# A change to a kernel

A Trainium2 kernel in raw Bass. Each change is traced through the code before it is run; then its result is given, and at the end why.

## The kernel

This version passes the check below. Parts that the changes do not touch are left out, as marked.

~~~python
from contextlib import ExitStack
import numpy as np
import concourse.bass as bass
from concourse import mybir
ALU = mybir.AluOpType
ACT = mybir.ActivationFunctionType
AX = mybir.AxisListType
F32 = mybir.dt.float32
F16 = mybir.dt.float16
BF16 = mybir.dt.bfloat16
P = 128
C = 64
WS = 8
HEADS = 72
H = W = 112
J = H // 2
PIX = J * W
KH = H // 2
KW = W // 2 + 1
KP = KH // 2
FR = 2 * KW
FP = 128
ROWS = 4
CHUNKS = J // ROWS
N4 = ROWS * W
BANK = 512
GN_EPS = 1e-5
def above_zero(count):
    return not isinstance(count, int) or count > 0
class Count:
    def __init__(self):
        self.value = 0
    def next(self):
        self.value += 1
        return self.value
def constants():
# ... lines 37 to 63 left out
    return {k: np.ascontiguousarray(v, np.float32) for k, v in made.items()}
def pairs(eng, images, step):
    if images > 2:
        step(0)
    if images > 4:
        with eng.Fori(1, images // 2 - 1) as t:
            step(t)
def overlapped(eng, images, prep, conv, rest):
    def step(t):
        for odd in range(2):
            prep(2 * t + (2 + odd), odd)
            conv(2 * t + (1 + odd), 1 - odd)
            rest(2 * t + odd, odd)
    prep(0, 0)
    prep(1, 1)
    conv(0, 0)
    pairs(eng, images, step)
    conv(images - 1, 1)
    rest(images - 2, 0)
    rest(images - 1, 1)
def local_conv_and_forward_dft(nc, B, x, weight, alpha, cst, x1, xf):
    with ExitStack() as ctx:
        sb = lambda name, shape, dt=F32: ctx.enter_context(nc.sbuf_tensor("a_" + name, shape, dt))
        sem = lambda name: ctx.enter_context(nc.semaphore("a_" + name))
        ps = ctx.enter_context(nc.psum_tensor("a_ps", [P, 8, BANK], F32))
        xc = sb("xc", [P, 2, J, W])
        x1s = sb("x1s", [P, J, W])
        signs = sb("signs", [P, 2, J + 1, W + 2], BF16)
        xh = sb("xh", [P, C, W])
        yw = sb("yw", [P, 2, KH, C])
        freq = sb("freq", [P, KP, FP])
        wraw = sb("wraw", [C, C, 9])
        wpos = sb("wpos", [C, C, 9])
        wtern = sb("wtern", [C, C, 9])
        wst = sb("wst", [P, 2, 3, 2, C], BF16)
        ident = sb("ident", [P, P])
        group = sb("group", [P, P])
        fh = sb("fh", [H, 2 * KH])
        fw = sb("fw", [W, 2, FR])
        alph = sb("alph", [P, 1])
        bn = sb("bn", [P, CHUNKS, 6])
        mv = sb("mv", [P, 2])
        stx = sb("stx", [P, 2, 2])
        sty = sb("sty", [P, 2, 2])
        negm = sb("negm", [P, 2])
        gst = sb("gst", [P, 4])
        rstd = sb("rstd", [P, 1])
# ... lines 111 to 113 left out
        w_tern = sem("w_tern")
        w_turned = sem("w_turned")
        w_put = sem("w_put")
        x_in = [sem("x_in0"), sem("x_in1")]
        x_stats = sem("x_stats")
        x_mean = sem("x_mean")
        neg_mean = sem("neg_mean")
        signed = sem("signed")
        conv_done = sem("conv_done")
        x1_done = sem("x1_done")
        x1_out = sem("x1_out")
        x1_stats = sem("x1_stats")
        x1_group = sem("x1_group")
        x1_var = sem("x1_var")
        x1_std = sem("x1_std")
        x1_rstd = sem("x1_rstd")
        xh_in = sem("xh_in")
        dft_done = sem("dft_done")
        dft_copied = sem("dft_copied")
        dc_done = sem("dc_done")
        freq_out = sem("freq_out")
        prep_at, conv_at, rest_at = sem("prep_at"), sem("conv_at"), sem("rest_at")
        GROUPS = C // 4 + KP // 4
        block = ctx.enter_context(nc.Block())
        @block.sync
        def _(sp):
            for dst, src in ((wraw[:], weight.rearrange("o c h w -> o c (h w)")), (ident[:], cst["ident"]),
                             (group[:], cst["group"]), (fh[:], cst["fwd_h"]),
                             (fw[:], cst["fwd_w"].rearrange("h (r f) -> h r f", r=2)),
                             (alph[0:C], alpha), (alph[C:P], alpha)):
                sp.dma_start(dst, src).then_inc(cst_in, 16)
            def load(n, odd):
                for half in range(2):
                    src = x[bass.ds(n, 1)].rearrange("b c (s j) w -> s (b c) j w", s=2)[half]
                    sp.dma_start(xc[C * half:C * half + C, odd], src).then_inc(x_in[odd], 16)
            def turn(n):
                sp.wait_ge(x1_out, 16 * (n + 1))
                sp.nop(nofuse=True)
                if above_zero(n):
                    sp.wait_ge(dft_done, n * GROUPS - (GROUPS - C // 4))
                    sp.nop(nofuse=True)
                for hp in range(2):
                    src = x1[bass.ds(n, 1)].rearrange("b hp c j w -> hp (b j) c w")[hp]
                    sp.dma_start(xh[J * hp:J * hp + J], src).then_inc(xh_in, 16)
            load(0, 0)
            load(1, 1)
            def step(t):
                for odd in range(2):
                    sp.wait_ge(x1_done, (2 * t + (odd + 1)) * CHUNKS)
                    sp.nop(nofuse=True)
                    load(2 * t + (2 + odd), odd)
                    turn(2 * t + odd)
            pairs(sp, B, step)
            turn(B - 2)
            turn(B - 1)
        @block.gpsimd
        def _(pool):
            pool.memset(signs[:], 0.0)
            pool.memset(freq[:], 0.0)
            pool.memset(wst[:], 0.0).then_inc(pads, 1)
            def store_x1(n):
                pool.wait_ge(x1_done, (n + 1) * CHUNKS)
                pool.nop(nofuse=True)
                dst = x1[bass.ds(n, 1)].rearrange("b hp c j w -> (b hp c) j w")
                pool.dma_start(dst, x1s[:]).then_inc(x1_out, 16)
            def store_freq(n):
                pool.wait_ge(dft_copied, (n + 1) * GROUPS)
                pool.nop(nofuse=True)
                pool.wait_ge(dc_done, n + 1)
                pool.nop(nofuse=True)
                dst = xf[:, :, bass.ds(n, 1)].rearrange("k p b f -> p k (b f)")
                pool.dma_start(dst, freq[:]).then_inc(freq_out, 16)
            overlapped(pool, B, lambda n, odd: None, lambda n, odd: store_x1(n), lambda n, odd: store_freq(n))
            pool.wait_ge(x1_out, 16 * B)
            pool.wait_ge(freq_out, 16 * B)
        @block.vector
        def _(dve):
            EDGE = 0.5493061443340549
            dve.wait_ge(cst_in, 16 * 7)
            dve.tensor_scalar(wpos[:], wraw[:], EDGE, None, ALU.is_gt).then_inc(w_tern, 1)
            dve.tensor_scalar(wtern[:], wraw[:], -EDGE, None, ALU.is_lt).then_inc(w_tern, 1)
            dve.wait_ge(w_tern, 2)
            dve.tensor_tensor(wtern[:], wpos[:], wtern[:], ALU.subtract).then_inc(w_tern, 1)
            dve.wait_ge(w_turned, 3)
            dve.wait_ge(pads, 1)
            for ky in range(3):
                for q in range(2):
                    pr, rp = divmod(ky + q, 2)
                    dve.tensor_copy(wst[C * rp:C * rp + C, pr, :, q, :],
                                    ps[0:C, ky, 0:3 * C].rearrange("c (k o) -> c k o", k=3)).then_inc(w_put, 1)
            def moments(st, at, before):
                dve.wait_ge(at, before + 1)
                dve.nop(nofuse=True)
                dve.bn_aggr(mv[:], bn[:]).then_inc(at, 1)
                dve.wait_ge(at, before + 2)
                dve.tensor_copy(st[:, 0:1], mv[:, 0:1])
                return dve.scalar_tensor_tensor(st[:, 1:2], mv[:, 0:1], mv[:, 0:1], mv[:, 1:2],
                                                ALU.mult, ALU.add)
            def prep(n, odd):
                dve.wait_ge(x_in[odd], 16 * (n + (2 - odd)))
                for c in range(CHUNKS):
                    ins = dve.bn_stats(bn[:, c], xc[:, odd, ROWS * c:ROWS * c + ROWS].rearrange("p a w -> p (a w)"))
                ins.then_inc(prep_at, 1)
                moments(stx[:, odd], prep_at, 2 * n).then_inc(x_stats, 1)
            def conv(n, odd):
                if above_zero(16 * n):
                    dve.wait_ge(x1_out, 16 * n)
                for c in range(CHUNKS):
                    half, at = divmod(ROWS * c, J // 2)
                    here = slice(C * half, C * half + C)
                    dve.wait_ge(conv_done, n * CHUNKS + (c + 1))
                    for hp in range(2):
                        rows = slice(C * hp, C * hp + C)
                        ins = dve.scalar_tensor_tensor(
                            x1s[rows, ROWS * c:ROWS * c + ROWS], ps[rows, c % 3, 0:N4].rearrange("p (a w) -> p a w", a=ROWS),
                            alph[rows], xc[here, odd, 2 * at + hp:2 * (at + ROWS):2], ALU.mult, ALU.add)
                    ins.then_inc(x1_done, 1)
                dve.wait_ge(x1_done, (n + 1) * CHUNKS)
                for c in range(CHUNKS):
                    ins = dve.bn_stats(bn[:, c], x1s[:, ROWS * c:ROWS * c + ROWS].rearrange("p a w -> p (a w)"))
                ins.then_inc(conv_at, 1)
                moments(sty[:, odd], conv_at, 2 * n).then_inc(x1_stats, 1)
            def rest(n, odd):
                dve.wait_ge(x1_group, n + 1)
                if above_zero(n):
                    dve.wait_ge(dc_done, n)
                dve.tensor_copy(gst[:, 0:2], ps[:, 7, 0:2]).then_inc(rest_at, 1)
                dve.wait_ge(rest_at, n * 3 + 1)
                dve.scalar_tensor_tensor(gst[:, 2:3], gst[:, 0:1], gst[:, 0:1], gst[:, 1:2],
                                         ALU.mult, ALU.subtract).then_inc(rest_at, 1)
                dve.wait_ge(rest_at, n * 3 + 2)
                if above_zero(n * GROUPS):
                    dve.wait_ge(dft_copied, n * GROUPS)
                dve.tensor_scalar(gst[:, 3:4], gst[:, 2:3], -1.0, GN_EPS, ALU.mult, ALU.add).then_inc(x1_var, 1)
                dve.wait_ge(x1_std, n + 1)
                dve.reciprocal(rstd[:], rstd[:]).then_inc(rest_at, 1)
                dve.wait_ge(rest_at, n * 3 + 3)
                dve.scalar_tensor_tensor(dc[:], gst[:, 0:1], -float(H), rstd[:], ALU.mult, ALU.mult).then_inc(x1_rstd, 1)
                dve.wait_ge(x1_rstd, n + 1)
                dve.wait_ge(dft_copied, n * GROUPS + (C // 4 + 1))
                dve.tensor_tensor(freq[0:C, 0, 0:1], freq[0:C, 0, 0:1], dc[0:C], ALU.add).then_inc(dc_done, 1)
            overlapped(dve, B, prep, conv, rest)
        @block.scalar
        def _(act):
            act.wait_ge(pads, 1)
            def prep(n, odd):
                act.wait_ge(x_mean, n + 1)
                act.activation(negm[:, odd:odd + 1], ps[:, 3, 0:1], ACT.Copy, scale=-1.0).then_inc(neg_mean, 1)
                act.wait_ge(neg_mean, n + 1)
                if above_zero((n - 1) * CHUNKS):
                    act.wait_ge(conv_done, (n - 1) * CHUNKS)
                for half in range(2):
                    here, at = slice(C * half, C * half + C), J // 2 * half
                    act.activation(signs[C:P, odd, at:at + J // 2, 1:W + 1], xc[here, odd, 0:J:2], ACT.Sign,
                                   bias=negm[here, odd:odd + 1]).then_inc(signed, 1)
                    act.activation(signs[0:C, odd, at + 1:at + 1 + J // 2, 1:W + 1], xc[here, odd, 1:J:2], ACT.Sign,
                                   bias=negm[here, odd:odd + 1]).then_inc(signed, 1)
            def rest(n, odd):
                for g in range(C // 4):
                    act.wait_ge(dft_done, n * GROUPS + (g + 1))
                    act.activation(yw[0:W, :, :, 4 * g:4 * g + 4].rearrange("w r k c -> w c k r"),
                                   ps[0:W, 4 + g % 3, 0:4 * H].rearrange("w (c k r) -> w c k r", c=4, r=2),
                                   ACT.Copy).then_inc(dft_copied, 1)
                act.wait_ge(x1_var, n + 1)
                act.activation(rstd[:], gst[:, 3:4], ACT.Sqrt).then_inc(x1_std, 1)
                act.wait_ge(x1_rstd, n + 1)
                if above_zero(16 * n):
                    act.wait_ge(freq_out, 16 * n)
                for g in range(KP // 4):
                    act.wait_ge(dft_done, n * GROUPS + (C // 4 + g + 1))
                    act.activation(freq[:, 4 * g:4 * g + 4, 0:FR],
                                   ps[:, 4 + (C // 4 + g) % 3, 0:4 * FR].rearrange("p (k f) -> p k f", k=4), ACT.Copy,
                                   scale=rstd[:]).then_inc(dft_copied, 1)
            overlapped(act, B, prep, lambda n, odd: None, rest)
        @block.tensor
        def _(pe):
            pe.wait_ge(w_tern, 3)
            for ky in range(3):
                for kx in range(3):
                    ins = pe.transpose(ps[0:C, ky, C * kx:C * kx + C], wtern[:, :, 3 * ky + kx], ident[0:C, 0:C])
                ins.then_inc(w_turned, 1)
            pe.wait_ge(w_put, 6)
            def prep(n, odd):
                pe.wait_ge(x_stats, n + 1)
                if above_zero(n):
                    pe.wait_ge(neg_mean, n)
                pe.matmul(ps[:, 3, 0:2], group[:], stx[:, odd], start=True, stop=True,
                          skip_group_check=True).then_inc(x_mean, 1)
            def conv(n, odd):
                pe.wait_ge(signed, 4 * (n + 1))
                for c in range(CHUNKS):
                    if above_zero(n * CHUNKS + max(c - 2, 0)):
                        pe.wait_ge(x1_done, n * CHUNKS + max(c - 2, 0))
                    for t in range(6):
                        pr, kx = divmod(t, 3)
                        ins = pe.matmul(ps[:, c % 3, 0:N4], wst[:, pr, kx].rearrange("p q o -> p (q o)"),
                                        signs[:, odd, ROWS * c + pr:ROWS * c + pr + ROWS, kx:kx + W],
                                        start=(t == 0), stop=(t == 5))
                    ins.then_inc(conv_done, 1)
            def rest(n, odd):
                pe.wait_ge(x1_stats, n + 1)
                if above_zero(n):
                    pe.wait_ge(x1_var, n)
                pe.matmul(ps[:, 7, 0:2], group[:], sty[:, odd], start=True, stop=True,
                          skip_group_check=True).then_inc(x1_group, 1)
                pe.wait_ge(xh_in, 32 * (n + 1))
                for g in range(C // 4):
                    if above_zero(n * GROUPS + max(g - 2, 0)):
                        pe.wait_ge(dft_copied, n * GROUPS + max(g - 2, 0))
                    for c in range(4):
                        ins = pe.matmul(ps[0:W, 4 + g % 3, H * c:H * c + H], xh[0:H, 4 * g + c], fh[:],
                                        start=(c == 0), stop=(c == 3), skip_group_check=True)
                    ins.then_inc(dft_done, 1)
                for g in range(KP // 4):
                    pe.wait_ge(dft_copied, n * GROUPS + (C // 4 if g == 0 else C // 4 + g - 2))
                    for k in range(4 * g, 4 * g + 4):
                        for r in range(2):
                            ins = pe.matmul(ps[:, 4 + (C // 4 + g) % 3, FR * (k % 4):FR * (k % 4) + FR],
                                            yw[0:W, r, 2 * k:2 * k + 2].rearrange("w k c -> w (k c)"), fw[:, r],
                                            start=(k % 4 == 0 and r == 0), stop=(k % 4 == 3 and r == 1),
                                            skip_group_check=True)
                    ins.then_inc(dft_done, 1)
            overlapped(pe, B, prep, conv, rest)
def mix_frequencies(nc, B, weight, xf, yf):
    with ExitStack() as ctx:
        sb = lambda name, shape, dt=F32: ctx.enter_context(nc.sbuf_tensor("b_" + name, shape, dt))
        sem = lambda name: ctx.enter_context(nc.semaphore("b_" + name))
        ps = ctx.enter_context(nc.psum_tensor("b_ps", [P, 8, BANK], F32))
# ... lines 342 to 351 left out
        PER = min(BANK // (2 * B), 8)
        GROUPS = -(-KW // PER)
        block = ctx.enter_context(nc.Block())
        @block.sync
        def _(sp):
            def load(k, odd):
                for half in range(2):
                    if above_zero((k - 1) * GROUPS):
                        sp.wait_ge(mixed[half], (k - 1) * GROUPS)
                        sp.nop(nofuse=True)
                src = weight.rearrange("c o (k two) w r -> two k c o w r", two=2)
                for half in range(2):
                    sp.dma_start(wt[C * half:C * half + C, odd],
                                 src[half, bass.ds(k, 1)].rearrange("k c o w r -> (k c) o (w r)")
                                 ).then_inc(loaded[odd], 16)
                sp.dma_start(xs[:, odd], xf[bass.ds(k, 1)].rearrange("k p b f -> (k p) (b f)")).then_inc(loaded[odd], 16)
            load(0, 0)
            load(1, 1)
            with sp.Fori(0, KP // 2 - 1) as t:
                for odd in range(2):
                    load(2 * t + (2 + odd), odd)
        @block.gpsimd
        def _(pool):
            pool.memset(ys[:], 0.0).then_inc(padded, 1)
            def store(k, odd):
                for half in range(2):
                    pool.wait_ge(copied[half], (k + 1) * GROUPS)
                    pool.nop(nofuse=True)
                pool.dma_start(yf[bass.ds(k, 1)].rearrange("k p b f -> (k p) (b f)"), ys[:, odd]
                               ).then_inc(stored[odd], 16)
            store(0, 0)
            store(1, 1)
            with pool.Fori(1, KP // 2) as t:
                for odd in range(2):
                    store(2 * t + odd, odd)
            for odd in range(2):
                pool.wait_ge(stored[odd], 16 * (KP // 2))
        def take(eng, copy, half, between):
            def body(k, odd):
                if above_zero(8 * (k - odd)):
                    eng.wait_ge(stored[odd], 8 * (k - odd))
                for g in range(GROUPS):
                    lo, hi = g * PER, min(g * PER + PER, KW)
                    eng.wait_ge(mixed[half], k * GROUPS + (g + 1))
                    copy(ys[C * half:C * half + C, odd, :, lo:hi].rearrange("p b w r -> p w b r"),
                         ps[C * half:C * half + C, 4 * half + g % 4, 0:2 * B * (hi - lo)].rearrange(
                             "p (w b r) -> p w b r", b=B, r=2)).then_inc(copied[half], 1)
                    if g == GROUPS // 2:
                        between(k, odd)
            def step(t):
                for odd in range(2):
                    body(2 * t + odd, odd)
            eng.wait_ge(padded, 1)
            step(0)
            with eng.Fori(1, KP // 2 - 1) as t:
                step(t)
            step(KP // 2 - 1)
        @block.scalar
        def _(act):
            take(act, lambda o, i: act.activation(o, i, ACT.Copy), 0, lambda k, odd: None)
        @block.vector
        def _(dve):
            def turn(k, odd):
                dve.wait_ge(loaded[odd], 24 * (k + (2 - odd)))
                for half in range(2):
                    if above_zero((k - 1) * GROUPS):
                        dve.wait_ge(mixed[half], (k - 1) * GROUPS)
                dve.tensor_scalar(xj[:, odd, :, 0:KW, 0], xs[:, odd, :, 0:KW, 1], -1.0, None, ALU.mult)
                dve.tensor_copy(xj[:, odd, :, 0:KW, 1], xs[:, odd, :, 0:KW, 0]).then_inc(turned, 1)
            turn(0, 0)
            turn_next = lambda k, odd: turn(k + 1, 1 - odd) if not isinstance(k, int) or k < KP - 1 else None
            take(dve, lambda o, i: dve.tensor_copy(o, i), 1, turn_next)
        @block.tensor
        def _(pe):
            def body(k, odd):
                pe.wait_ge(loaded[odd], 24 * (k + (2 - odd)))
                pe.wait_ge(turned, k + 1)
                for g in range(GROUPS):
                    lo, hi = g * PER, min(g * PER + PER, KW)
                    for half in range(2):
                        if above_zero(k * GROUPS + (g - 3)):
                            pe.wait_ge(copied[half], k * GROUPS + (g - 3))
                            pe.nop(nofuse=True)
                    for f in range(lo, hi):
                        at = 2 * B * (f - lo)
                        for r, src in ((0, xs), (1, xj)):
                            for half in range(2):
                                rows = slice(C * half, C * half + C)
                                ins = pe.matmul(ps[rows, 4 * half + g % 4, at:at + 2 * B], wt[rows, odd, :, f, r],
                                                src[rows, odd, :, f], start=(f == lo and r == 0),
                                                stop=(f == hi - 1 and r == 1), skip_group_check=True)
                                if f == hi - 1 and r == 1:
                                    ins.then_inc(mixed[half], 1)
            body(0, 0)
            body(1, 1)
            with pe.Fori(1, KP // 2) as t:
                for odd in range(2):
                    body(2 * t + odd, odd)
TOK = WS * WS
A7 = H // (2 * WS)
Q7 = W // (2 * WS)
QTOK = Q7 * 2 * TOK
QW = W // 4
PW = QW + 2
CROWS = 8
RING = 24
NQ = CROWS * QW
PRODUCTS = (("o", 0, 2), ("o", 2, 2), ("o", 1, 2), ("a", 1, 2), ("a", 0, 2), ("a", 2, 2), ("c", 1, 2), ("c", 0, 2),
            ("c", 2, 1))
CONV_BANKS = (0, 1, 6, 7)
GROUPS = 5
PLANE = {"c": 0, "o": 3, "a": 6}
E_AT, X0_AT, X2_AT, SLOTS = 9, 7, 13, 14
HALVES = 3
FIRST_TAP = [sum(taps for _, _, taps in PRODUCTS[:p]) for p in range(len(PRODUCTS))]
TAPS = sum(taps for _, _, taps in PRODUCTS)
CONV_MMS = TAPS * 4 * 3
NP = len(PRODUCTS)
ORDER = [(p, i) for p in range(NP) for i in range(12 * PRODUCTS[p][2])]
FIRST_ORDER = sorted(ORDER, key=lambda o: o[0] < NP - 1 and o[1] >= 3 * PRODUCTS[o[0]][2] or 2 * (o[0] == NP - 1))
NB, NT = HALVES, NP - HALVES
EARLY = 4
COPIED = (1, 4, 7, 10)
HALF_ROWS = ((slice(0, C), slice(C, P), 2), (slice(C, P), slice(0, C), 1))
NCH = 15
EPS = 1e-6
def prepare_weights(nc, args, cst, to):
    with ExitStack() as ctx:
        sb = lambda name, shape, dt=F32: ctx.enter_context(nc.sbuf_tensor("w_" + name, shape, dt))
        sem = lambda name: ctx.enter_context(nc.semaphore("w_" + name))
        ps = ctx.enter_context(nc.psum_tensor("w_ps", [P, 8, BANK], F32))
# ... lines 483 to 492 left out
        scale = sb("scale", [P, C])
# ... lines 494 to 502 left out
        LOADS = [
# ... lines 504 to 522 left out
        def _(sp):
            for dst, src in LOADS:
                if len(src.shape) == 1:
                    src = src.rearrange("(c i) -> c i", i=1)
                sp.dma_start(dst, src).then_inc(loaded, 16)
        @block.gpsimd
        def _(pool):
            pool.memset(to["wst"][:], 0.0).then_inc(cleared, 1)
        @block.scalar
        def _(act):
            done = Count()
            act.wait_ge(loaded, 16 * len(LOADS))
            act.activation(soft[:], scale[:], ACT.Abs).then_inc(act_at, 1)
            act.wait_ge(act_at, done.next())
            act.activation(soft[:], soft[:], ACT.Exp, scale=-1.0).then_inc(act_at, 1)
            act.wait_ge(act_at, done.next())
            act.activation(soft[:], soft[:], ACT.Ln, bias=1.0).then_inc(soft_done, 1)
        @block.tensor
        def _(pe):
            pe.wait_ge(loaded, 16 * len(LOADS))
            pe.transpose(ps[0:C, 7, 0:P], qkw[:], to["ident"][:])
            pe.transpose(ps[0:C, 7, P:P + C], vw[:], to["ident"][0:C, 0:C])
            pe.wait_ge(reordered, 1)
            pe.transpose(ps[0:C, 7, P + C:2 * P], pw_turned[:], to["ident"][0:C, 0:C]).then_inc(turned, 1)
            pe.wait_ge(scaled_up, 1)
            for ky in range(7):
                if ky >= 2:
                    pe.wait_ge(split, ky - 1)
                for t in range(TAPS):
                    ins = pe.transpose(ps[0:C, 3 * (ky % 2) + t // 8, C * (t % 8):C * (t % 8) + C],
                                       parts[:, :, ky, t], to["ident"][0:C, 0:C])
                ins.then_inc(turned, 1)
            pe.wait_ge(put, 1)
            pe.matmul(ps[0:C, 7, 0:1], to["wproj"][0:C], sbias[0:C], start=True, stop=True, skip_group_check=True)
            pe.matmul(ps[C:P, 7, 0:1], to["wproj"][0:C], sbias[0:C], start=True, stop=True, skip_group_check=True
                      ).then_inc(bias_sum, 1)
        @block.vector
        def _(dve):
# ... lines 561 to 567 left out
            dve.wait_ge(dve_at, done.next())
            dve.tensor_scalar(top[:], top[:], 1e-30, None, ALU.max).then_inc(dve_at, 1)
            dve.wait_ge(dve_at, done.next())
            dve.reciprocal(up[:], top[:]).then_inc(dve_at, 1)
            dve.wait_ge(dve_at, done.next())
            dve.tensor_scalar(to["unscale"][:], top[:], 1.0 / 256, None, ALU.mult)
            dve.tensor_scalar(conv_w[:], conv_w[:], up[:], 256.0, ALU.mult, ALU.mult).then_inc(dve_at, 1)
            dve.wait_ge(dve_at, done.next())
            h = conv_w[0:C].rearrange("o c (y x) -> o c y x", y=7)
# ... lines 577 to 589 left out
            dve.wait_ge(soft_done, 1)
            dve.scalar_tensor_tensor(soft[:], scale[:], 0.0, soft[:], ALU.max, ALU.add).then_inc(dve_at, 1)
            dve.wait_ge(dve_at, done.next())
            dve.reciprocal(inv_sc[:], soft[:]).then_inc(dve_at, 1)
            dve.wait_ge(dve_at, done.next())
            dve.tensor_tensor(qkvb[:, C:2 * C], qkvb[:, C:2 * C], pos[:], ALU.add).then_inc(dve_at, 1)
            dve.wait_ge(dve_at, done.next())
            for k in range(2):
# ... lines 598 to 618 left out
                    ins = dve.tensor_tensor(to["wst"][C * rp:C * rp + C, 1, pr, :, q], got, high, ALU.subtract)
# ... lines 620 to 623 left out
                        ins = dve.tensor_scalar(to["spread"][:, d], taps[:, t], stencil[:, d, t:t + 1], None, ALU.mult)
                    else:
                        ins = dve.scalar_tensor_tensor(to["spread"][:, d], taps[:, t], stencil[:, d, t:t + 1],
                                                       to["spread"][:, d], ALU.mult, ALU.add)
# ... lines 628 to 631 left out
PIECES = (14, 26, 38, 52, 72, 112, 188)
FIRST_PIECES = (0, 40, 0, 64, 0, 150, 188)
STAT_BANK = (4, 2)
def image_steps(eng, images, bring, both, last):
    def step(t):
        for odd in range(2):
            bring(2 * t + (1 + odd), 1 - odd)
            both(2 * t + (1 + odd), 1 - odd, True)
# ... lines 640 to 645 left out
def large_conv_and_attention(nc, B, args, cst, x1, yf, out):
    with ExitStack() as keep:
        sb = lambda name, shape, dt=F32: keep.enter_context(nc.sbuf_tensor("c_" + name, shape, dt))
# ... lines 649 to 653 left out
        wst = sb("wst", [P, 2, 4, TAPS, 2, C], F16)
# ... lines 655 to 661 left out
        spread = sb("spread", [P, WS, P])
# ... lines 663 to 666 left out
        sem = lambda name: keep.enter_context(nc.semaphore("c_" + name))
        ps = keep.enter_context(nc.psum_tensor("c_ps", [P, 8, BANK], F32))
# ... lines 669 to 679 left out
        st = sb("st", [P, 2])
        gst = sb("gst", [P, 4])
# ... lines 682 to 715 left out
        def pad_put(k):
            return tn[:, k % 2, PLANE["o"] + 1:SLOTS:X0_AT - PLANE["o"] - 1, :, 1:1 + QW]
        def pad_get(odd):
            return xr[:, odd].rearrange("p j (i r) -> p r j i", r=4)
        def x2_copy(i):
            return kvm[:].rearrange("p w q x -> p (w q x)")[:, N4 * (i % 2):N4 * (i % 2) + N4]
# ... lines 722 to 726 left out
        def _(sp):
            def load_ys(n):
                if above_zero(16 * n):
                    sp.wait_ge(s.c1_done, 16 * n)
                    sp.nop(nofuse=True)
                src = yf[:, :, bass.ds(n, 1)].rearrange("k (kp o) b f -> (k kp) o (b f)", kp=2)
                sp.dma_start(ys[0:KH], src).then_inc(s.ys_in, 16)
                sp.dma_start(ys[64:64 + KH, :, 0:FP - 1], src[:, :, 1:FP]).then_inc(s.ys_in, 16)
            def load_x1(n, odd, a):
                sp.dma_start(xr[:, odd, 8 * a:8 * a + 8],
                             x1[bass.ds(n, 1)].rearrange("b hp c j w -> (b hp c) j w")[:, 8 * a:8 * a + 8]
                             ).then_inc((x1_in if a < A7 - 1 else x1_end)[odd], 16)
            def load_next(t, odd, a):
                p = (odd + a) % 2
                sp.wait_ge(out_done[p], (A7 * t + ((A7 * odd + a - p) // 2 + 1)) * 32)
                sp.nop(nofuse=True)
                load_x1(2 * t + (2 + odd), odd, a)
            def store(t, odd, more):
                n = 2 * t + odd
                for a in range(A7):
                    sp.wait_ge(s.xo_done, n * A7 + (a + 1))
                    sp.nop(nofuse=True)
                    for hp in range(2):
                        dst = out[bass.ds(n, 1), :, 16 * a:16 * a + 16].rearrange(
                            "b c (j hp) w -> hp (b c) j w", hp=2)[hp]
                        sp.dma_start(dst, xr[C * hp:C * hp + C, odd, 8 * a:8 * a + 8]).then_inc(out_done[(odd + a) % 2], 16)
                    if more and a:
                        load_next(t, odd, a - 1)
                if more:
                    load_next(t, odd, A7 - 1)
            sp.wait_ge(s.zeros, 1)
            load_ys(0)
            for a in range(A7):
                load_x1(0, 0, a)
            load_ys(1)
            for a in range(A7):
                load_x1(1, 1, a)
            def step(t):
                for odd in range(2):
                    load_ys(2 * t + (2 + odd))
                    store(t, odd, True)
            pairs(sp, B, step)
            store(B // 2 - 1, 0, False)
            store(B // 2 - 1, 1, False)
            for p in range(2):
                sp.wait_ge(out_done[p], B // 2 * (A7 * 32))
# ... lines 773 to 967 left out
            def deviation(count):
                act.wait_ge(s.var_done, count + 1)
                act.activation(gst[:, 3:4], gst[:, 3:4], ACT.Sqrt).then_inc(s.std_done, 1)
# ... lines 971 to 1477 left out
def build(nc, a, cst, x1, xf, yf, out):
    B = a["x"].shape[0]
# ... lines 1480 to 1483 left out
def kernel(**inputs):
# ... lines 1485 to 1491 left out
    for name, a in inputs.items():
        arrays[f"in_{name}"] = a = _np.ascontiguousarray(a)
        args[name] = nc.dram_tensor(f"in_{name}", a.shape, f32, kind="ExternalInput").ap()
    for name, a in constants().items():
        arrays[f"cst_{name}"] = a
        cst[name] = nc.dram_tensor(f"cst_{name}", a.shape, f32, kind="ExternalInput").ap()
    B = inputs["x"].shape[0]
    x1 = nc.dram_tensor("x1", (B, 2, C, J, W), f32, kind="Internal").ap()
    xf = nc.dram_tensor("xf", (KP, P, B, FP), f32, kind="Internal").ap()
    yf = nc.dram_tensor("yf", (KP, P, B, FP), f32, kind="Internal").ap()
    out = nc.dram_tensor("out", (B, C, H, W), f32, kind="ExternalOutput").ap()
# ... lines 1503 to 1505 left out
~~~

## The check

Each version is built for the chip and then run in the instruction-level simulator with its race detector on. The run must end, and the outputs must be finite and agree with the reference within bounds. A version can fail by a data race, a semaphore race, a deadlock, NaN or inf, wrong values, a read of memory that it has not written, or a refusal by the build. The simulator fills memory that was never written with NaN and refuses most reads of bytes that still belong to an earlier tile. The race detector takes semaphore waits and drains, with what follows from them, as order. Queue order serves between TensorE's matmuls and transposes, except in the row-tile case below; on another engine it does not order a compute instruction's write after an earlier compute instruction's read, whatever the distance. It also counts as data races, when nothing orders them, two engines on one PSUM bank and 32-partition quadrant, reads included; two matmuls from different row tiles of one tiling mode into one bank and quadrant; and two Pool instructions in which different Q7 cores both read or both write the same 16 partitions, the cores being counted from each operand's start partition. A wait on an engine's compute instruction covers its earlier compute instructions. Most reads of SBUF or PSUM bytes last written under another tensor's name are refused, padding included.

## Change 1, to the kernel above

~~~diff
--- before.py
+++ after.py
@@ -68,19 +68,26 @@
     if images > 4:
         with eng.Fori(1, images // 2 - 1) as t:
             step(t)
-def overlapped(eng, images, prep, conv, rest):
-    def step(t):
+def staged(eng, images, prep, step):
+    def full(t):
         for odd in range(2):
-            prep(2 * t + (2 + odd), odd)
-            conv(2 * t + (1 + odd), 1 - odd)
-            rest(2 * t + odd, odd)
+            step(2 * t + odd, odd, True, True, True)
     prep(0, 0)
-    prep(1, 1)
-    conv(0, 0)
-    pairs(eng, images, step)
-    conv(images - 1, 1)
-    rest(images - 2, 0)
-    rest(images - 1, 1)
+    step(-2, 0, True, True, False)
+    step(-1, 1, True, True, False)
+    if images > 4:
+        full(0)
+    if images > 6:
+        with eng.Fori(1, images // 2 - 2) as t:
+            full(t)
+    step(images - 4, 0, True, True, True)
+    step(images - 3, 1, True, False, True)
+    step(images - 2, 0, False, False, True)
+    step(images - 1, 1, False, False, True)
+X_PARTS = (5, 6, 7, 8, 9)
+MEAN_AT = 11
+SIGNS_AT = (11, 12, 13, 13)
+VARIANCE_AT = 1
 def local_conv_and_forward_dft(nc, B, x, weight, alpha, cst, x1, xf):
     with ExitStack() as ctx:
         sb = lambda name, shape, dt=F32: ctx.enter_context(nc.sbuf_tensor("a_" + name, shape, dt))
@@ -89,11 +96,11 @@
         xc = sb("xc", [P, 2, J, W])
         x1s = sb("x1s", [P, J, W])
         signs = sb("signs", [P, 2, J + 1, W + 2], BF16)
-        xh = sb("xh", [P, C, W])
+        xh = sb("xh", [P, 2, C, W])
         yw = sb("yw", [P, 2, KH, C])
         freq = sb("freq", [P, KP, FP])
         wraw = sb("wraw", [C, C, 9])
-        wpos = sb("wpos", [C, C, 9])
+        wpos = x1s[0:C].rearrange("p j w -> p (j w)")[:, 0:9 * C].rearrange("p (c t) -> p c t", t=9)
         wtern = sb("wtern", [C, C, 9])
         wst = sb("wst", [P, 2, 3, 2, C], BF16)
         ident = sb("ident", [P, P])
@@ -101,7 +108,8 @@
         fh = sb("fh", [H, 2 * KH])
         fw = sb("fw", [W, 2, FR])
         alph = sb("alph", [P, 1])
-        bn = sb("bn", [P, CHUNKS, 6])
+        bnx = sb("bnx", [P, CHUNKS, 6])
+        bn1 = sb("bn1", [P, CHUNKS, 6])
         mv = sb("mv", [P, 2])
         stx = sb("stx", [P, 2, 2])
         sty = sb("sty", [P, 2, 2])
@@ -121,19 +129,20 @@
         signed = sem("signed")
         conv_done = sem("conv_done")
         x1_done = sem("x1_done")
-        x1_out = sem("x1_out")
+        x1_out = [sem("x1_out0"), sem("x1_out1")]
         x1_stats = sem("x1_stats")
         x1_group = sem("x1_group")
         x1_var = sem("x1_var")
         x1_std = sem("x1_std")
         x1_rstd = sem("x1_rstd")
-        xh_in = sem("xh_in")
+        xh_in = [sem("xh_in0"), sem("xh_in1")]
         dft_done = sem("dft_done")
         dft_copied = sem("dft_copied")
         dc_done = sem("dc_done")
         freq_out = sem("freq_out")
         prep_at, conv_at, rest_at = sem("prep_at"), sem("conv_at"), sem("rest_at")
         GROUPS = C // 4 + KP // 4
+        group_at = lambda c: range(GROUPS * c // CHUNKS, GROUPS * (c + 1) // CHUNKS)
         block = ctx.enter_context(nc.Block())
         @block.sync
         def _(sp):
@@ -146,15 +155,16 @@
                 for half in range(2):
                     src = x[bass.ds(n, 1)].rearrange("b c (s j) w -> s (b c) j w", s=2)[half]
                     sp.dma_start(xc[C * half:C * half + C, odd], src).then_inc(x_in[odd], 16)
-            def turn(n):
-                sp.wait_ge(x1_out, 16 * (n + 1))
-                sp.nop(nofuse=True)
-                if above_zero(n):
-                    sp.wait_ge(dft_done, n * GROUPS - (GROUPS - C // 4))
+            def turn(n, odd):
+                for half in range(2):
+                    sp.wait_ge(x1_out[half], 16 * (n + 1))
+                    sp.nop(nofuse=True)
+                if above_zero(n - 1):
+                    sp.wait_ge(dft_done, (n - 1) * GROUPS - (GROUPS - C // 4))
                     sp.nop(nofuse=True)
                 for hp in range(2):
                     src = x1[bass.ds(n, 1)].rearrange("b hp c j w -> hp (b j) c w")[hp]
-                    sp.dma_start(xh[J * hp:J * hp + J], src).then_inc(xh_in, 16)
+                    sp.dma_start(xh[J * hp:J * hp + J, odd], src).then_inc(xh_in[odd], 16)
             load(0, 0)
             load(1, 1)
             def step(t):
@@ -162,20 +172,22 @@
                     sp.wait_ge(x1_done, (2 * t + (odd + 1)) * CHUNKS)
                     sp.nop(nofuse=True)
                     load(2 * t + (2 + odd), odd)
-                    turn(2 * t + odd)
+                    turn(2 * t + odd, odd)
             pairs(sp, B, step)
-            turn(B - 2)
-            turn(B - 1)
+            turn(B - 2, 0)
+            turn(B - 1, 1)
         @block.gpsimd
         def _(pool):
             pool.memset(signs[:], 0.0)
             pool.memset(freq[:], 0.0)
             pool.memset(wst[:], 0.0).then_inc(pads, 1)
             def store_x1(n):
-                pool.wait_ge(x1_done, (n + 1) * CHUNKS)
-                pool.nop(nofuse=True)
                 dst = x1[bass.ds(n, 1)].rearrange("b hp c j w -> (b hp c) j w")
-                pool.dma_start(dst, x1s[:]).then_inc(x1_out, 16)
+                for half in range(2):
+                    rows = slice(J // 2 * half, J // 2 * half + J // 2)
+                    pool.wait_ge(x1_done, n * CHUNKS + CHUNKS // 2 * (half + 1))
+                    pool.nop(nofuse=True)
+                    pool.dma_start(dst[:, rows], x1s[:, rows]).then_inc(x1_out[half], 16)
             def store_freq(n):
                 pool.wait_ge(dft_copied, (n + 1) * GROUPS)
                 pool.nop(nofuse=True)
@@ -183,17 +195,23 @@
                 pool.nop(nofuse=True)
                 dst = xf[:, :, bass.ds(n, 1)].rearrange("k p b f -> p k (b f)")
                 pool.dma_start(dst, freq[:]).then_inc(freq_out, 16)
-            overlapped(pool, B, lambda n, odd: None, lambda n, odd: store_x1(n), lambda n, odd: store_freq(n))
-            pool.wait_ge(x1_out, 16 * B)
+            def step(n, odd, conv, prep, rest):
+                if conv:
+                    store_x1(n + 2)
+                if rest:
+                    store_freq(n)
+            staged(pool, B, lambda n, odd: None, step)
+            for half in range(2):
+                pool.wait_ge(x1_out[half], 16 * B)
             pool.wait_ge(freq_out, 16 * B)
         @block.vector
         def _(dve):
             EDGE = 0.5493061443340549
             dve.wait_ge(cst_in, 16 * 7)
-            dve.tensor_scalar(wpos[:], wraw[:], EDGE, None, ALU.is_gt).then_inc(w_tern, 1)
+            dve.tensor_scalar(wpos, wraw[:], EDGE, None, ALU.is_gt).then_inc(w_tern, 1)
             dve.tensor_scalar(wtern[:], wraw[:], -EDGE, None, ALU.is_lt).then_inc(w_tern, 1)
             dve.wait_ge(w_tern, 2)
-            dve.tensor_tensor(wtern[:], wpos[:], wtern[:], ALU.subtract).then_inc(w_tern, 1)
+            dve.tensor_tensor(wtern[:], wpos, wtern[:], ALU.subtract).then_inc(w_tern, 1)
             dve.wait_ge(w_turned, 3)
             dve.wait_ge(pads, 1)
             for ky in range(3):
@@ -201,7 +219,7 @@
                     pr, rp = divmod(ky + q, 2)
                     dve.tensor_copy(wst[C * rp:C * rp + C, pr, :, q, :],
                                     ps[0:C, ky, 0:3 * C].rearrange("c (k o) -> c k o", k=3)).then_inc(w_put, 1)
-            def moments(st, at, before):
+            def moments(bn, st, at, before):
                 dve.wait_ge(at, before + 1)
                 dve.nop(nofuse=True)
                 dve.bn_aggr(mv[:], bn[:]).then_inc(at, 1)
@@ -209,31 +227,34 @@
                 dve.tensor_copy(st[:, 0:1], mv[:, 0:1])
                 return dve.scalar_tensor_tensor(st[:, 1:2], mv[:, 0:1], mv[:, 0:1], mv[:, 1:2],
                                                 ALU.mult, ALU.add)
+            def x_part(n, odd, lo, hi):
+                if lo == 0:
+                    dve.wait_ge(x_in[odd], 16 * (n + (2 - odd)))
+                for c in range(lo, hi):
+                    ins = dve.bn_stats(bnx[:, c], xc[:, odd, ROWS * c:ROWS * c + ROWS].rearrange("p a w -> p (a w)"))
+                if hi == CHUNKS:
+                    ins.then_inc(prep_at, 1)
             def prep(n, odd):
-                dve.wait_ge(x_in[odd], 16 * (n + (2 - odd)))
-                for c in range(CHUNKS):
-                    ins = dve.bn_stats(bn[:, c], xc[:, odd, ROWS * c:ROWS * c + ROWS].rearrange("p a w -> p (a w)"))
-                ins.then_inc(prep_at, 1)
-                moments(stx[:, odd], prep_at, 2 * n).then_inc(x_stats, 1)
-            def conv(n, odd):
-                if above_zero(16 * n):
-                    dve.wait_ge(x1_out, 16 * n)
-                for c in range(CHUNKS):
-                    half, at = divmod(ROWS * c, J // 2)
-                    here = slice(C * half, C * half + C)
-                    dve.wait_ge(conv_done, n * CHUNKS + (c + 1))
-                    for hp in range(2):
-                        rows = slice(C * hp, C * hp + C)
-                        ins = dve.scalar_tensor_tensor(
-                            x1s[rows, ROWS * c:ROWS * c + ROWS], ps[rows, c % 3, 0:N4].rearrange("p (a w) -> p a w", a=ROWS),
-                            alph[rows], xc[here, odd, 2 * at + hp:2 * (at + ROWS):2], ALU.mult, ALU.add)
-                    ins.then_inc(x1_done, 1)
-                dve.wait_ge(x1_done, (n + 1) * CHUNKS)
-                for c in range(CHUNKS):
-                    ins = dve.bn_stats(bn[:, c], x1s[:, ROWS * c:ROWS * c + ROWS].rearrange("p a w -> p (a w)"))
-                ins.then_inc(conv_at, 1)
-                moments(sty[:, odd], conv_at, 2 * n).then_inc(x1_stats, 1)
-            def rest(n, odd):
+                x_part(n, odd, 0, CHUNKS)
+                moments(bnx, stx[:, odd], prep_at, 2 * n).then_inc(x_stats, 1)
+            def x1_part(n, c):
+                dve.wait_ge(x1_done, n * CHUNKS + (c + 1))
+                ins = dve.bn_stats(bn1[:, c], x1s[:, ROWS * c:ROWS * c + ROWS].rearrange("p a w -> p (a w)"))
+                if c == CHUNKS - 1:
+                    ins.then_inc(conv_at, 1)
+            def conv_part(n, odd, c):
+                half, at = divmod(ROWS * c, J // 2)
+                if c % (CHUNKS // 2) == 0 and above_zero(16 * n):
+                    dve.wait_ge(x1_out[half], 16 * n)
+                here = slice(C * half, C * half + C)
+                dve.wait_ge(conv_done, n * CHUNKS + (c + 1))
+                for hp in range(2):
+                    rows = slice(C * hp, C * hp + C)
+                    ins = dve.scalar_tensor_tensor(
+                        x1s[rows, ROWS * c:ROWS * c + ROWS], ps[rows, c % 3, 0:N4].rearrange("p (a w) -> p a w", a=ROWS),
+                        alph[rows], xc[here, odd, 2 * at + hp:2 * (at + ROWS):2], ALU.mult, ALU.add)
+                ins.then_inc(x1_done, 1)
+            def variance(n):
                 dve.wait_ge(x1_group, n + 1)
                 if above_zero(n):
                     dve.wait_ge(dc_done, n)
@@ -245,46 +266,86 @@
                 if above_zero(n * GROUPS):
                     dve.wait_ge(dft_copied, n * GROUPS)
                 dve.tensor_scalar(gst[:, 3:4], gst[:, 2:3], -1.0, GN_EPS, ALU.mult, ALU.add).then_inc(x1_var, 1)
+            def deviation(n):
                 dve.wait_ge(x1_std, n + 1)
                 dve.reciprocal(rstd[:], rstd[:]).then_inc(rest_at, 1)
                 dve.wait_ge(rest_at, n * 3 + 3)
                 dve.scalar_tensor_tensor(dc[:], gst[:, 0:1], -float(H), rstd[:], ALU.mult, ALU.mult).then_inc(x1_rstd, 1)
+            def center(n):
                 dve.wait_ge(x1_rstd, n + 1)
                 dve.wait_ge(dft_copied, n * GROUPS + (C // 4 + 1))
                 dve.tensor_tensor(freq[0:C, 0, 0:1], freq[0:C, 0, 0:1], dc[0:C], ALU.add).then_inc(dc_done, 1)
-            overlapped(dve, B, prep, conv, rest)
+            def step(n, odd, conv, prep, rest):
+                for c in range(CHUNKS):
+                    if conv:
+                        conv_part(n + 2, odd, c)
+                        if c:
+                            x1_part(n + 2, c - 1)
+                    if rest and c == VARIANCE_AT:
+                        variance(n)
+                    if rest and c == VARIANCE_AT + 2:
+                        deviation(n)
+                    if prep and c in X_PARTS:
+                        i = X_PARTS.index(c)
+                        x_part(n + 3, 1 - odd, 3 * i, min(3 * i + 3, CHUNKS))
+                        if c == X_PARTS[-1]:
+                            moments(bnx, stx[:, 1 - odd], prep_at, 2 * (n + 3)).then_inc(x_stats, 1)
+                if conv:
+                    x1_part(n + 2, CHUNKS - 1)
+                    if above_zero(n + 1):
+                        dve.wait_ge(x1_group, n + 1)
+                    moments(bn1, sty[:, odd], conv_at, 2 * (n + 2)).then_inc(x1_stats, 1)
+                if rest:
+                    center(n)
+            staged(dve, B, prep, step)
         @block.scalar
         def _(act):
             act.wait_ge(pads, 1)
-            def prep(n, odd):
+            def mean(n, odd):
                 act.wait_ge(x_mean, n + 1)
                 act.activation(negm[:, odd:odd + 1], ps[:, 3, 0:1], ACT.Copy, scale=-1.0).then_inc(neg_mean, 1)
-                act.wait_ge(neg_mean, n + 1)
-                if above_zero((n - 1) * CHUNKS):
-                    act.wait_ge(conv_done, (n - 1) * CHUNKS)
-                for half in range(2):
-                    here, at = slice(C * half, C * half + C), J // 2 * half
-                    act.activation(signs[C:P, odd, at:at + J // 2, 1:W + 1], xc[here, odd, 0:J:2], ACT.Sign,
-                                   bias=negm[here, odd:odd + 1]).then_inc(signed, 1)
-                    act.activation(signs[0:C, odd, at + 1:at + 1 + J // 2, 1:W + 1], xc[here, odd, 1:J:2], ACT.Sign,
-                                   bias=negm[here, odd:odd + 1]).then_inc(signed, 1)
-            def rest(n, odd):
-                for g in range(C // 4):
-                    act.wait_ge(dft_done, n * GROUPS + (g + 1))
+            def sign(n, odd, half, rp):
+                if half == rp == 0:
+                    act.wait_ge(neg_mean, n + 1)
+                    if above_zero((n - 1) * CHUNKS):
+                        act.wait_ge(conv_done, (n - 1) * CHUNKS)
+                here, at = slice(C * half, C * half + C), J // 2 * half
+                to, first = (slice(0, C), at + 1) if rp else (slice(C, P), at)
+                act.activation(signs[to, odd, first:first + J // 2, 1:W + 1], xc[here, odd, rp:J:2], ACT.Sign,
+                               bias=negm[here, odd:odd + 1]).then_inc(signed, 1)
+            def prep(n, odd):
+                mean(n, odd)
+                for i in range(4):
+                    sign(n, odd, i // 2, i % 2)
+            def take(n, g):
+                act.wait_ge(dft_done, n * GROUPS + (g + 1))
+                if g < C // 4:
                     act.activation(yw[0:W, :, :, 4 * g:4 * g + 4].rearrange("w r k c -> w c k r"),
                                    ps[0:W, 4 + g % 3, 0:4 * H].rearrange("w (c k r) -> w c k r", c=4, r=2),
                                    ACT.Copy).then_inc(dft_copied, 1)
-                act.wait_ge(x1_var, n + 1)
-                act.activation(rstd[:], gst[:, 3:4], ACT.Sqrt).then_inc(x1_std, 1)
-                act.wait_ge(x1_rstd, n + 1)
-                if above_zero(16 * n):
-                    act.wait_ge(freq_out, 16 * n)
-                for g in range(KP // 4):
-                    act.wait_ge(dft_done, n * GROUPS + (C // 4 + g + 1))
-                    act.activation(freq[:, 4 * g:4 * g + 4, 0:FR],
-                                   ps[:, 4 + (C // 4 + g) % 3, 0:4 * FR].rearrange("p (k f) -> p k f", k=4), ACT.Copy,
-                                   scale=rstd[:]).then_inc(dft_copied, 1)
-            overlapped(act, B, prep, lambda n, odd: None, rest)
+                    return
+                if g == C // 4:
+                    act.wait_ge(x1_rstd, n + 1)
+                    if above_zero(16 * n):
+                        act.wait_ge(freq_out, 16 * n)
+                g -= C // 4
+                act.activation(freq[:, 4 * g:4 * g + 4, 0:FR],
+                               ps[:, 4 + (C // 4 + g) % 3, 0:4 * FR].rearrange("p (k f) -> p k f", k=4), ACT.Copy,
+                               scale=rstd[:]).then_inc(dft_copied, 1)
+            def step(n, odd, conv, prep, rest):
+                for c in range(CHUNKS):
+                    if rest:
+                        for g in group_at(c):
+                            take(n, g)
+                        if c == VARIANCE_AT + 1:
+                            act.wait_ge(x1_var, n + 1)
+                            act.activation(rstd[:], gst[:, 3:4], ACT.Sqrt).then_inc(x1_std, 1)
+                    if prep and c == MEAN_AT:
+                        mean(n + 3, 1 - odd)
+                    for i in range(4):
+                        if prep and c == SIGNS_AT[i]:
+                            sign(n + 3, 1 - odd, i // 2, i % 2)
+            staged(act, B, prep, step)
         @block.tensor
         def _(pe):
             pe.wait_ge(w_tern, 3)
@@ -299,41 +360,53 @@
                     pe.wait_ge(neg_mean, n)
                 pe.matmul(ps[:, 3, 0:2], group[:], stx[:, odd], start=True, stop=True,
                           skip_group_check=True).then_inc(x_mean, 1)
-            def conv(n, odd):
-                pe.wait_ge(signed, 4 * (n + 1))
-                for c in range(CHUNKS):
-                    if above_zero(n * CHUNKS + max(c - 2, 0)):
-                        pe.wait_ge(x1_done, n * CHUNKS + max(c - 2, 0))
-                    for t in range(6):
-                        pr, kx = divmod(t, 3)
-                        ins = pe.matmul(ps[:, c % 3, 0:N4], wst[:, pr, kx].rearrange("p q o -> p (q o)"),
-                                        signs[:, odd, ROWS * c + pr:ROWS * c + pr + ROWS, kx:kx + W],
-                                        start=(t == 0), stop=(t == 5))
-                    ins.then_inc(conv_done, 1)
-            def rest(n, odd):
+            def conv_part(n, odd, c):
+                pe.wait_ge(signed, 4 * n + (2 if ROWS * (c + 1) < J // 2 else 4))
+                if above_zero(n * CHUNKS + max(c - 2, 0)):
+                    pe.wait_ge(x1_done, n * CHUNKS + max(c - 2, 0))
+                for t in range(6):
+                    pr, kx = divmod(t, 3)
+                    ins = pe.matmul(ps[:, c % 3, 0:N4], wst[:, pr, kx].rearrange("p q o -> p (q o)"),
+                                    signs[:, odd, ROWS * c + pr:ROWS * c + pr + ROWS, kx:kx + W],
+                                    start=(t == 0), stop=(t == 5))
+                ins.then_inc(conv_done, 1)
+            def spread(n, odd):
                 pe.wait_ge(x1_stats, n + 1)
                 if above_zero(n):
                     pe.wait_ge(x1_var, n)
                 pe.matmul(ps[:, 7, 0:2], group[:], sty[:, odd], start=True, stop=True,
                           skip_group_check=True).then_inc(x1_group, 1)
-                pe.wait_ge(xh_in, 32 * (n + 1))
-                for g in range(C // 4):
+            def dft(n, odd, g):
+                if g == 0:
+                    pe.wait_ge(xh_in[odd], 16 * (n + (2 - odd)))
+                if g < C // 4:
                     if above_zero(n * GROUPS + max(g - 2, 0)):
                         pe.wait_ge(dft_copied, n * GROUPS + max(g - 2, 0))
                     for c in range(4):
-                        ins = pe.matmul(ps[0:W, 4 + g % 3, H * c:H * c + H], xh[0:H, 4 * g + c], fh[:],
+                        ins = pe.matmul(ps[0:W, 4 + g % 3, H * c:H * c + H], xh[0:H, odd, 4 * g + c], fh[:],
                                         start=(c == 0), stop=(c == 3), skip_group_check=True)
-                    ins.then_inc(dft_done, 1)
-                for g in range(KP // 4):
-                    pe.wait_ge(dft_copied, n * GROUPS + (C // 4 if g == 0 else C // 4 + g - 2))
-                    for k in range(4 * g, 4 * g + 4):
+                else:
+                    pe.wait_ge(dft_copied, n * GROUPS + (g if g == C // 4 else g - 2))
+                    k0 = 4 * (g - C // 4)
+                    for k in range(k0, k0 + 4):
                         for r in range(2):
-                            ins = pe.matmul(ps[:, 4 + (C // 4 + g) % 3, FR * (k % 4):FR * (k % 4) + FR],
+                            ins = pe.matmul(ps[:, 4 + g % 3, FR * (k % 4):FR * (k % 4) + FR],
                                             yw[0:W, r, 2 * k:2 * k + 2].rearrange("w k c -> w (k c)"), fw[:, r],
                                             start=(k % 4 == 0 and r == 0), stop=(k % 4 == 3 and r == 1),
                                             skip_group_check=True)
-                    ins.then_inc(dft_done, 1)
-            overlapped(pe, B, prep, conv, rest)
+                ins.then_inc(dft_done, 1)
+            def step(n, odd, conv, prep_next, rest):
+                for c in range(CHUNKS):
+                    if conv:
+                        conv_part(n + 2, odd, c)
+                    if rest and c == 0:
+                        spread(n, odd)
+                    if rest:
+                        for g in group_at(c):
+                            dft(n, odd, g)
+                    if prep_next and c == MEAN_AT:
+                        prep(n + 3, 1 - odd)
+            staged(pe, B, prep, step)
 def mix_frequencies(nc, B, weight, xf, yf):
     with ExitStack() as ctx:
         sb = lambda name, shape, dt=F32: ctx.enter_context(nc.sbuf_tensor("b_" + name, shape, dt))
~~~

### Trace

1. Hunks in order.
   - `overlapped` becomes `staged`: a step at n does conv n+2, prep n+3, rest n.
   - `xh` gets two slots. `wpos` becomes a view of `x1s`. `bn` splits into `bnx` and `bn1`.
   - `x1_out` splits per half and `xh_in` per parity. `group_at` is new.
   - SP: `turn(n, odd)`, with its reuse wait one image later.
   - Pool: the x1 store is split into two row halves.
   - DVE: chunkwise `conv_part`, `x1_part`, `x_part`, plus `variance`, `deviation`, `center`.
   - ACT: `mean`, `sign`, `take`, interleaved. PE: `conv_part`, `spread`, `dft`, interleaved; the signed wait is split.

2. Is every image covered? B=4: prep 0; step(-2) conv 0, prep 1; step(-1) conv 1, prep 2; step(0) conv 2, prep 3, rest 0; step(1) conv 3, rest 1; then rest 2 and 3. B=8: `full(0)` gives 0,1, `Fori(1, 2)` gives 2,3, and the tail gives 4..7. Parities match. B is not printed; B=2 would repeat work, but the large `Fori` structure points to a larger batch.

3. Does it fit? Bytes per partition: xc 50176, x1s 25088, signs 25992, xh 57344, yw 28672, freq 14336, wraw and wtern 4608, wst 1536, ident and group 1024, fh 448, fw 912, bnx and bn1 672. The sum is 210808. Eight small tensors add 76, or 256 if each is padded to 32, giving about 211,100. The Trainium skill's SBUF page leaves about 208 KiB = 212992. It fits by less than 2 KB. A separate `wpos` of 2304 would not, so the view is what makes room. Lines 111 to 113 are left out; `dc` and some semaphores must be there.

4. `wpos` takes 576 of the 6272 floats in a row of `x1s`, partitions 0..63. Does the first `x1s` write race its read? The read is the `subtract`, incrementing `w_tern` to 3. PE waits `w_tern, 3` before the transposes, and DVE waits `w_turned, 3` before any conv. That is ordered, and the bytes keep one tensor name. Later reads of `x1s` follow full rewrites.

5. x1s reuse. Chunk 0 has half 0. Chunk 7 starts at row 28, so half 1. Both satisfy `c % 7 == 0` and wait `x1_out[half], 16 * n`. The store for half 0 waits n*14+7, for half 1 n*14+14, with rows 0..27 and 28..55. One store per semaphore is in flight, because DVE cannot produce the next half before the last store landed. What of DVE's own bn_stats reads, a write-after-read queue order does not cover? `x1_part(n, 13)` increments `conv_at`, and `moments` waits for it, covering all earlier DVE reads.

6. Statistics scratch. `bn1` is rewritten after `moments` waited `before + 2` on bn_aggr; the same holds for `bnx`. `mv` is shared: each `moments` waits for a bn_stats issued after the previous `moments`, so its mv readers are covered. `prep_at` and `conv_at` rise 2 per image, matching 2*(n+3) and 2*(n+2). X_PARTS slices are 0-3, 3-6, 6-9, 9-12, 12-14: all 14 chunks.

7. `sty[:, odd]` for image n+2 overwrites image n's, which PE's `spread(n)` reads. The wait `x1_group, n + 1` closes it. `stx[:, 1 - odd]` for n+3 overwrites n+1's; PE's mean matmul for n+1 precedes conv n+2, whose `conv_done` DVE has taken by chunk 9.

8. signs, first half. PE waits 4n+2 for c ≤ 5. Chunk 5 reads rows 20..24; half 0 wrote 0..27 above and 1..28 below. Chunk 6 reads up to row 28 and waits 4n+4. For reuse, sign(N) waits `conv_done, (N - 1) * CHUNKS`, so image N-2 is done. `negm` reuse by ACT: mean(n+3) waits `x_mean`, and that matmul follows PE chunk 11 of n+2, which waited for all signs of n+1.

9. xc reuse. SP waits `x1_done` for image n. That covers DVE's x_part and conv reads, and through conv_done and `signed` the ACT reads. `x_in` steps 32 per parity: n=0 waits 32, n=1 waits 32, n=2 waits 64.

10. xh reuse. `turn(2, 0)` waits dft_done ≥ 16, image 0's sixteen reading groups; turn(3) waits 39 = 23+16. Turns 0 and 1 need none. Both x1_out halves are waited before reading x1. `xh_in[odd]` uses the 32-per-parity formula.

11. DFT banks. group_at: c=0 {0}, c=1 {1,2}, c=2 {3}, c=9 {14,15}, c=10 {16,17}, c=13 {21,22}; all 23. Group g waits for g-2 copies, which frees bank 4+g%3. Group 16 waits 16 copies for yw, and group 17 waits only 15, but PE already passed 16. The next image's g=0 waits all. ACT rewrites yw only after dft_done of the next image, behind the readers in PE order. Banks 0-2, 3, 4-6 and 7 stay disjoint. Bank 7: spread(n) waits `x1_var, n`, after DVE's copy; bank 3 waits `neg_mean`.

12. rstd, gst, dc, freq. Sqrt at c=2 waits `x1_var`, behind `dft_copied, n * GROUPS`, so the old scale readers are finished. variance waits `dc_done, n` before gst and dc change. The first freq copy, g=16, waits `x1_rstd` and `freq_out, 16 * n`. center waits n*23+17, the copy of k 0..3. The store waits for both.

13. Can it deadlock? In step n, ACT needs x1_var at c=2, from DVE c=1, which needs spread at PE c=0 and prior steps. ACT g=16 needs deviation at DVE c=3. PE prep at c=11 needs DVE moments at c=9, which needs load(n+3); SP issues that after image n+1 and turn(n). turn(n+1), before the next load, needs dft of n-1, from the previous step. ACT signs at c=11..13 need a conv_done already reached. ACT g=21,22 need dft, issued before PE's next conv. Pool's store_freq(n-1) precedes store_x1(n+2) and needs only step n-1. No cycle appears.

14. Nothing stays open. The riskiest new accesses are the `wpos` view, closed by `dve.wait_ge(w_turned, 3)`, and PE's early conv on half the signs, closed by the c ≤ 5 row bound. The space margin is narrow but positive. The forecast is a pass.

Verdict before the run: it passes the check (chance of passing: 87 in 100).

### Result

The version passed the check.

## Why change 1 passed

A near version deadlocked:

~~~text
DeadlockException: Deadlock detected!
simulate(): machine quiescent with 12 timeline(s) still parked — deadlock:
  Core 0: ACT waits for PE, PE waits for ACT.
  The program has branches, so an instruction said to be still to come may never run.
  Core 0: ACT is stuck at I-1414 (Activation, kernel.py:306): a_x_mean (Sem108) is 2 and must be >= 3. PE I-2202 (Matmult, kernel.py:361) would add 1, but comes 43 instructions after I-2153, where PE is stuck; 5 more instructions would add to it.
[cut]
~~~

From that version to this one:

~~~diff
--- before.py
+++ after.py
@@ -343,7 +343,7 @@
                     if prep and c == MEAN_AT:
                         mean(n + 3, 1 - odd)
-                    if prep and c in SIGNS_AT:
-                        i = SIGNS_AT.index(c)
-                        sign(n + 3, 1 - odd, i // 2, i % 2)
+                    for i in range(4):
+                        if prep and c == SIGNS_AT[i]:
+                            sign(n + 3, 1 - odd, i // 2, i % 2)
             staged(act, B, prep, step)
         @block.tensor
~~~

`SIGNS_AT = (11, 12, 13, 13)` puts two of an image's four `Sign` activations at c=13. PE counts all four: `pe.wait_ge(signed, 4 * n + (2 if ROWS * (c + 1) < J // 2 else 4))`. The line that keeps the count right is `for i in range(4):` with `if prep and c == SIGNS_AT[i]:`. It issues signs 0 and 1 at c=11 and 12, then 2 and 3 at c=13.

The near version used `c in SIGNS_AT` and `SIGNS_AT.index(c)`. `index(13)` returns 2, so sign 3 was never issued. `prep(0, 0)` gives `signed` 4, and the step at -2 adds only 3, making 7. In the step at -1, PE convolves image 1. Chunks 0 to 5 wait for 6 and pass, while chunk 6 waits for 8. The prep matmul for image 2 comes later, at c=11, so `a_x_mean` stays at 2 while ACT waits for 3. That is the message's wait. It does not name PE's blocked wait, but the count puts it at chunk 6.

The deciding rule comes from the code: each stage must issue as many increments as its consumer's formula counts. The message confirms the resulting cycle.

The trace in hindsight. The forecast was right. Step 8 recounts correctly: chunk 5 reads rows 20 to 24, chunk 6 reads up to row 28 and waits for all four signs. The space sum of 210808, the `group_at` values and the `X_PARTS` slices also recount. The gap is in steps 8 and 13: they use "ACT signs at c=11..13" and the total of four per image, but never expand `SIGNS_AT` with its repeated 13. Step 13's "No cycle appears" thus rests on a count not made, the very one the near version got wrong. Step 3 notes left-out lines 111 to 113, and B is unprinted in step 2. The pass settles fit and absence of deadlock in the simulator; a chip run is not run.

To carry over. When one loop's work is spread over the steps of another by a table of positions, expand the table, repeated entries included, and compare the increments issued per image with the number the waiting engine's formula expects.
